# A change to a kernel

A Trainium2 kernel in Tile for eight cores. Each change is traced through the code before it is run; then its result is given, and at the end why.

## The inputs

From the reference program:

~~~python
kernel_name = 'mk_macaron_d2_jaxref_r8_be6ae6'
~~~

The reference program's inputs, by name, type and shape, before any split over the cores:

~~~text
L0_attn_x: bfloat16 [16, 512, 128]
L0_attn_WQ: bfloat16 [128, 128]
L0_attn_WK: bfloat16 [128, 128]
L0_attn_WV: bfloat16 [128, 128]
L0_ffn_Wg: bfloat16 [128, 8]
L0_ffn_bg: bfloat16 [8]
L0_ffn_W1: bfloat16 [8, 128, 512]
L0_ffn_b1: bfloat16 [8, 512]
L0_ffn_W2: bfloat16 [8, 512, 128]
L0_ffn_b2: bfloat16 [8, 128]
L1_attn_W_in: bfloat16 [512, 128]
L1_attn_conv_w1: bfloat16 [256, 4]
L1_attn_conv_b1: bfloat16 [256]
L1_attn_conv_w2: bfloat16 [256, 4]
L1_attn_conv_b2: bfloat16 [256]
L1_attn_conv_gates: bfloat16 [2]
L1_attn_W_x: bfloat16 [96, 256]
L1_attn_W_dt: bfloat16 [256, 64]
L1_attn_b_dt: bfloat16 [256]
L1_attn_A_log: bfloat16 [256, 16]
L1_attn_D_param: bfloat16 [256]
L1_attn_W_out: bfloat16 [128, 256]
L1_ffn_gate_w: bfloat16 [128, 8]
L1_ffn_w1: bfloat16 [8, 128, 512]
L1_ffn_b1: bfloat16 [8, 512]
L1_ffn_w2: bfloat16 [8, 512, 128]
L1_ffn_b2: bfloat16 [8, 128]
L1_ffn_gamma: bfloat16 [128]
L1_ffn_beta: bfloat16 [128]
~~~

## The kernel

This version passes the check below. Parts that the changes do not touch are left out, as marked.

~~~python
import concourse.bass as bass
import concourse.tile as tile
from concourse import mybir
from concourse.masks import make_identity
A = mybir.AluOpType
F = mybir.ActivationFunctionType
AX = mybir.AxisListType
BF = mybir.dt.bfloat16
FH = mybir.dt.float16
F32 = mybir.dt.float32
I32 = mybir.dt.int32
U32 = mybir.dt.uint32
CAP = 2458.0
EPS = 1e-5
NEG = -1.0e30
ALL = [list(range(8))]
def input_shard_spec():
    return {"L0_attn_x": (("core_a", "core_b", "hbm"), None, None)}
def kernel(tc, ins, outs):
    from contextlib import ExitStack
    nc = tc.nc
    V, S, G, PE, SP = nc.vector, nc.scalar, nc.gpsimd, nc.tensor, nc.sync
    out = outs[0]
    es = ExitStack()
    with es:
        cst = es.enter_context(tc.sbuf_pool(name="cst", bufs=1))
        wk = es.enter_context(tc.sbuf_pool(name="wk", bufs=2))
        w1p = es.enter_context(tc.sbuf_pool(name="w1p", bufs=1))
        htp = es.enter_context(tc.sbuf_pool(name="htp", bufs=6))
        f2p = es.enter_context(tc.sbuf_pool(name="f2p", bufs=5))
        hp = es.enter_context(tc.sbuf_pool(name="hp", bufs=3))
        hcp = es.enter_context(tc.sbuf_pool(name="hcp", bufs=2))
        dap = es.enter_context(tc.sbuf_pool(name="dap", bufs=8))
        ygp = es.enter_context(tc.sbuf_pool(name="ygp", bufs=2))
        mm = es.enter_context(tc.psum_pool(name="mm", bufs=2))
        yp = es.enter_context(tc.psum_pool(name="yp", bufs=2))
        ap_ = es.enter_context(tc.psum_pool(name="ac", bufs=2))
        mp = es.enter_context(tc.psum_pool(name="mp", bufs=2))
        dram = es.enter_context(tc.tile_pool(name="dr", bufs=1, space=bass.MemoryType.DRAM))
        pid = V.partition_id()
        xin = ins["L0_attn_x"]
        xb = [w1p.tile([128, 4, 128], BF, name=f"xk0{h}") for h in range(2)]
        for h in range(2):
            SP.dma_start(out=xb[h][:], in_=xin[h, :, :].rearrange("(p j) d -> p j d", j=4))
        def load(name, shape, ap, dt=BF):
            t = cst.tile(shape, dt, name=name)
            SP.dma_start(out=t[:], in_=ap)
            return t
# ... lines 49 to 54 left out
        def load_moe(i, pre, w1, b1, w2, b2):
            W1[i] = cst.tile([128, 8, 512], BF, name=f"W1_{i}")
            W2[i] = cst.tile([128, 8, 4, 128], BF, name=f"W2_{i}")
            b1b[i] = load(f"b1b{i}", [128, 8, 4], ins[b1][:, :].rearrange("e (p c) -> p e c", c=4))
            b2r[i] = cst.tile([32, 4, 128], BF, name=f"b2r{i}")
            G.memset(b2r[i][:], 0.0)
            for q in range(4):
                SP.dma_start(out=W1[i][:, 2 * q : 2 * q + 2, :], in_=ins[w1][2 * q : 2 * q + 2, :, :].rearrange("e d f -> d e f"))
                SP.dma_start(out=W2[i][:, 2 * q : 2 * q + 2, :, :], in_=ins[w2][2 * q : 2 * q + 2, :, :].rearrange("e (p c) d -> p e c d", c=4))
            for j in range(4):
                SP.dma_start(out=b2r[i][8 * j : 8 * j + 8, j, :], in_=ins[b2][:, :])
        load_moe(0, "L0", "L0_ffn_W1", "L0_ffn_b1", "L0_ffn_W2", "L0_ffn_b2")
        WQ = load("WQ", [128, 128], ins["L0_attn_WQ"][:, :])
        WK = load("WK", [128, 128], ins["L0_attn_WK"][:, :])
        WV = load("WV", [128, 128], ins["L0_attn_WV"][:, :])
# ... lines 70 to 83 left out
        idf = cst.tile([128, 128], F32, name="idf")
        make_identity(nc, idf[:])
        idb = cst.tile([128, 128], BF, name="idb")
        idh = cst.tile([128, 128], FH, name="idh")
        G.tensor_copy(out=idb[:], in_=idf[:])
        G.tensor_copy(out=idh[:], in_=idf[:])
        onesb = cst.tile([128, 128], BF, name="onesb")
        G.memset(onesb[:], 1.0)
        U = cst.tile([128, 128], BF, name="U")
        G.affine_select(out=U[:], in_=onesb[:], pattern=[[1, 128]], compare_op=A.is_gt, fill=0.0, base=0, channel_multiplier=-1)
        cmask = cst.tile([128, 128], BF, name="cmask")
        G.memset(cmask[:], 0.0)
        G.affine_select(out=cmask[:], in_=cmask[:], pattern=[[-1, 128]], compare_op=A.is_ge, fill=NEG, base=0, channel_multiplier=1)
        iota8 = cst.tile([128, 8], F32, name="iota8")
        G.iota(iota8[:], pattern=[[1, 8]], base=0, channel_multiplier=0, allow_small_or_imprecise_dtypes=True)
        rtab = cst.tile([128, 16], F32, name="rtab")
        G.memset(rtab[:, 0:8], 1.0)
        G.memset(rtab[:, 8:16], 0.0)
        rlt = cst.tile([128, 8], F32, name="rlt")
        V.tensor_copy(out=rlt[:], in_=rtab[:, bass.ds(8 - pid, 8)])
        def tof(src, shape, name):
            t = cst.tile(shape, F32, name=name)
            G.tensor_copy(out=t[:], in_=src[:])
            return t
# ... lines 108 to 112 left out
        x = [cst.tile([128, 4, 128], F32, name=f"x{h}") for h in range(2)]
        for h in range(2):
            G.tensor_copy(out=x[h][:], in_=xb[h][:])
        def rsqrt(v, n):
            y = wk.tile([128, n], F32, name="rs_y")
            t = wk.tile([128, n], F32, name="rs_t")
            V.tensor_scalar(out=y[:].bitcast(I32), in0=v[:].bitcast(I32), scalar1=1, scalar2=None, op0=A.arith_shift_right)
            V.tensor_scalar(out=y[:].bitcast(I32), in0=y[:].bitcast(I32), scalar1=-1.0, scalar2=float(0x5F3759DF), op0=A.mult, op1=A.add)
            for _ in range(2):
                V.scalar_tensor_tensor(out=t[:], in0=y[:], scalar=-0.5, in1=y[:], op0=A.mult, op1=A.mult)
                V.tensor_tensor(out=t[:], in0=t[:], in1=v[:], op=A.mult)
                V.scalar_tensor_tensor(out=y[:], in0=t[:], scalar=1.5, in1=y[:], op0=A.add, op1=A.mult)
            return y
        epsq = cst.tile([128, 2], F32, name="epsq")
        G.memset(epsq[:, 0:1], EPS)
        G.memset(epsq[:, 1:2], EPS * EPS)
        def ln(h, dt, double=False, act=False, src=None):
            src = x[h] if src is None else src
            st = wk.tile([128, 4, 6], F32, name="ln_st")
            mv = wk.tile([128, 4, 2], F32, name="ln_mv")
# ... lines 133 to 138 left out
            if act:
                r = wk.tile([128, n], F32, name="ln_ra")
                lv = wk.tile([128, n], F32, name="ln_lv")
# ... lines 142 to 145 left out
            else:
                ve = wk.tile([128, n], F32, name=f"ln_ve{n}")
# ... lines 148 to 152 left out
            xn = f2p.tile([128, 4, 128], F32, name="f2k") if dt == F32 else wk.tile([128, 4, 128], dt, name="xnh")
            for j in range(4):
                V.tensor_scalar(out=xn[:, j, :], in0=src[:, j, :], scalar1=mv[:, j, 0:1], scalar2=r[:, j : j + 1], op0=A.subtract, op1=A.mult)
            if double:
                ca = wk.tile([128, 4], F32, name="ln_ca")
                cbv = wk.tile([128, 4], F32, name="ln_cb")
# ... lines 159 to 165 left out
        def residual(h, res, eng):
            ca, cbv = res
            for j in range(4):
                eng.tensor_scalar(out=x[h][:, j, :], in0=x[h][:, j, :], scalar1=ca[:, j : j + 1], scalar2=cbv[:, j : j + 1], op0=A.mult, op1=A.add)
        def route(h, xf, i):
            ps = mp.tile([128, 4, 8], F32, name="mps")
            for j in range(4):
                PE.matmul(ps[:, j, :], lhsT=xf[:, j * 128 : (j + 1) * 128], rhs=Wg[i][:], start=True, stop=True)
            yield
            lg = wk.tile([128, 4, 8], F32, name="lg")
            if i == 0:
                V.tensor_tensor(out=lg[:], in0=ps[:], in1=bg0[:].unsqueeze(1).to_broadcast([128, 4, 8]), op=A.add)
            else:
                V.tensor_copy(out=lg[:], in_=ps[:])
            mx = wk.tile([128, 4, 8], F32, name="mx")
            mi = wk.tile([128, 4, 8], U32, name="mi")
            for j in range(4):
                V.max(out=mx[:, j, :], in_=lg[:, j, :])
                V.max_index(out=mi[:, j, :], in_max=mx[:, j, :], in_values=lg[:, j, :])
            yield
            idx = wk.tile([128, 4, 2], F32, name="idx")
            V.tensor_copy(out=idx[:], in_=mi[:, :, 0:2])
            oh = wk.tile([128, 4, 2, 8], BF, name=f"oh{h}")
            for k in range(2):
                V.tensor_tensor(out=oh[:, :, k, :], in0=iota8[:].unsqueeze(1).to_broadcast([128, 4, 8]), in1=idx[:, :, k : k + 1].to_broadcast([128, 4, 8]), op=A.is_equal)
            df = wk.tile([128, 4], F32, name=f"df{h}")
            V.tensor_tensor(out=df[:], in0=mx[:, :, 0], in1=mx[:, :, 1], op=A.subtract)
            yield
            return oh, df
        def halfgates(df):
            th = wk.tile([128, 4], F32, name="th")
            S.activation(th[:], df[:], F.Tanh, scale=0.5)
            g = wk.tile([128, 4, 2], F32, name="g")
            V.tensor_scalar(out=g[:, :, 0], in0=th[:], scalar1=0.25, scalar2=0.25, op0=A.mult, op1=A.add)
            V.tensor_scalar(out=g[:, :, 1], in0=th[:], scalar1=-0.25, scalar2=0.25, op0=A.mult, op1=A.add)
            return g
        def gates(oh, g, h):
            w = wk.tile([128, 4, 8], F32, name=f"w{h}")
            t = wk.tile([128, 4, 8], F32, name="wt")
            V.tensor_tensor(out=w[:], in0=oh[:, :, 0, :], in1=g[:, :, 0:1].to_broadcast([128, 4, 8]), op=A.mult)
            V.tensor_tensor(out=t[:], in0=oh[:, :, 1, :], in1=g[:, :, 1:2].to_broadcast([128, 4, 8]), op=A.mult)
            V.tensor_tensor(out=w[:], in0=w[:], in1=t[:], op=A.add)
            return w
        def gatesT(w, h):
            ps = mp.tile([32, 128], F32, name="mps")
            PE.transpose(ps[:], w[:].rearrange("p j e -> p (j e)"), idf[:])
            wT = wk.tile([32, 128], FH, name=f"wT{h}")
            V.tensor_copy(out=wT[:], in_=ps[:])
            return wT
        def capacity(ohs):
            cps = mp.tile([128, 16], F32, name="mps")
# ... lines 217 to 221 left out
            mine = wk.tile([128, 16], F32, name="cmine")
            V.tensor_copy(out=mine[:], in_=cps[:])
            every = wk.tile([128, 8, 16], F32, name="cevery")
            with tc.collective(replica_groups=ALL, shared_outs=[every[:]], sems=1) as cc:
                (recv,) = cc.sems
                inc = cc.remote_dma_broadcast_einops(every[:], mine[:], remote_sem=recv, repeat="R p f -> S p R f")
                cc.wait_inc(recv, 16, acquire=[every[:]])
            pos = []
            for h in range(2):
                pps = mp.tile([128, 4, 16], F32, name="mps")
                seq = []
                for jj in range(4):
                    seq.append((pps[:], U, ohs[h][:, jj, :, :].rearrange("p k e -> p (k e)").unsqueeze(1).to_broadcast([128, 4, 16])))
                if h == 1:
                    for jj in range(4):
                        seq.append((pps[:], onesb, ohs[0][:, jj, :, :].rearrange("p k e -> p (k e)").unsqueeze(1).to_broadcast([128, 4, 16])))
                for jj in range(3):
                    seq.append((pps[:, jj + 1 :, :], idb, ohs[h][:, jj, :, :].rearrange("p k e -> p (k e)").unsqueeze(1).to_broadcast([128, 3 - jj, 16])))
                for q, (o, l, r) in enumerate(seq):
                    PE.matmul(o, lhsT=l[:], rhs=r, start=(q == 0), stop=(q == len(seq) - 1), skip_group_check=True)
                ph = wk.tile([128, 4, 16], F32, name=f"pos{h}")
                V.tensor_copy(out=ph[:], in_=pps[:])
                pos.append(ph)
            em = wk.tile([128, 8, 16], F32, name="em")
            V.tensor_tensor(out=em[:], in0=every[:], in1=rlt[:].unsqueeze(2).to_broadcast([128, 8, 16]), op=A.mult)
            base = wk.tile([128, 16], F32, name="base")
            V.reduce_sum(out=base[:], in_=em[:].rearrange("p r k -> p k r"), axis=AX.X)
            tot = wk.tile([128, 8], F32, name="tot")
            V.reduce_sum(out=tot[:], in_=every[:, :, 0:8].rearrange("p r k -> p k r"), axis=AX.X)
            V.tensor_tensor(out=base[:, 8:16], in0=base[:, 8:16], in1=tot[:], op=A.add)
            thr = wk.tile([128, 16], F32, name="thr")
            V.tensor_scalar(out=thr[:], in0=base[:], scalar1=-1.0, scalar2=CAP, op0=A.mult, op1=A.add)
            res = []
            for h in range(2):
                kp = wk.tile([128, 4, 16], F32, name="kp")
                V.tensor_tensor(out=kp[:], in0=pos[h][:], in1=thr[:].unsqueeze(1).to_broadcast([128, 4, 16]), op=A.is_lt)
                o2 = wk.tile([128, 4, 2, 8], F32, name=f"ohk{h}")
                V.tensor_tensor(out=o2[:].rearrange("p j k e -> p j (k e)"), in0=kp[:], in1=ohs[h][:].rearrange("p j k e -> p j (k e)"), op=A.mult)
                res.append(o2)
            return res
        class Moe:
            def __init__(self, i, h, pool=True, wide=0, yact=False):
                self.yact = yact
                self.i, self.h, self.pool, self.wide = i, h, pool, wide
                self.out = None
                self.hT = {}
                self.acc = None
                self.pend, self.ypend = [], []
                self.w = None
                self.done1 = self.done2 = 0
            def prep(self, act=False, lnact=False, src=None):
                h, i = self.h, self.i
                self.xT = wk.tile([128, 512], FH, name=f"xT{h}")
                xn, res = yield from ln(h, F32, double=(i == 1), act=lnact, src=src)
                ps = mp.tile([128, 512], F32, name="mps")
                for j in range(4):
                    PE.transpose(ps[:, j * 128 : (j + 1) * 128], xn[:, j, :], idf[:])
                yield
                self.xf = xf = f2p.tile([128, 512], F32, name="f2k")
                if act:
                    if i == 1:
                        S.activation(self.xT[:], ps[:], F.Identity, scale=gaf[:, 0:1], bias=bef[:, 0:1])
                    else:
                        S.copy(self.xT[:], ps[:])
                if i == 1:
                    V.tensor_scalar(out=xf[:], in0=ps[:], scalar1=gaf[:, 0:1], scalar2=bef[:, 0:1], op0=A.mult, op1=A.add)
                else:
                    V.tensor_copy(out=xf[:], in_=ps[:])
                if not act:
                    V.tensor_copy(out=self.xT[:], in_=xf[:])
                if res is not None:
                    residual(h, res, V if not act else G)
                yield
            def route(self):
                self.oh, self.df = yield from route(self.h, self.xf, self.i)
            def th(self):
                self.g = halfgates(self.df)
            def gate(self, oh=None):
                self.w = gates(self.oh if oh is None else oh, self.g, self.h)
            def mm1(self, e, c0, c1):
                i = self.i
                if c0 == 0:
                    if self.wide == 2:
                        t = w1p.tile([128, 4, 512], FH, name=f"{'BC'[e // 4]}b{e % 4}")
                        self.hT[e] = [t[:, 0:2, :], t[:, 2:4, :]]
                    elif self.wide == 1 and e >= 6:
                        self.hT[e] = [dap.tile([128, 2, 512], FH, name="dA")[:] for _ in range(2)]
                    else:
                        t = htp.tile([128, 4, 512], FH, name="hT")
                        self.hT[e] = [t[:, 0:2, :], t[:, 2:4, :]]
                hT = self.hT[e]
                for c in range(c0, c1):
                    ps = mm.tile([128, 512], F32, name="mm1")
                    PE.matmul(ps[:], lhsT=W1[i][:, e, c::4], rhs=self.xT[:], start=True, stop=True)
                    S.activation(hT[c // 2][:, c % 2, :], ps[:], F.Gelu if i == 1 else F.Gelu_apprx_tanh, bias=b1[i][:, e, c : c + 1])
            def mm2(self, e, j0, j1):
                i, h = self.i, self.h
                hT = self.hT[e]
                if j0 == 0:
                    if self.w is None and len(self.ypend) >= 2:
                        self.y = ap_.tile([128, 4, 128], F32, name="acc")
                    else:
                        self.y = yp.tile([128, 4, 128], F32, name="y")
# ... lines 325 to 331 left out
            def gate_y(self):
                while self.ypend and self.w is not None:
                    e, y = self.ypend.pop(0)
                    yg = ygp.tile([128, 4, 128], FH, name="yg")
                    V.tensor_tensor(out=yg[:], in0=y[:], in1=self.w[:, :, e : e + 1].to_broadcast([128, 4, 128]), op=A.mult)
                    self.pend.append((e, yg))
                    if e == (5 if self.pool else 2):
                        self.wT = gatesT(self.w, self.h)
                    if self.ypend:
                        self.flush()
            def flush(self):
                while self.pend:
                    e, yg = self.pend.pop(0)
                    first = 6 if self.pool else 0
                    if e < first:
                        self.last = G.tensor_tensor(out=x[self.h][:], in0=x[self.h][:], in1=yg[:], op=A.add)
                        continue
                    if e == first:
                        self.acc = ap_.tile([128, 4, 128], F32, name="acc")
                    PE.matmul(self.acc[:], lhsT=idh[:], rhs=yg[:], start=(e == first), stop=(e == 7), skip_group_check=True)
                    if e == 6:
                        PE.matmul(self.acc[:], lhsT=self.wT[:], rhs=b2r[self.i][:], start=False, stop=False, skip_group_check=True)
            def finish(self):
                self.gate_y()
                self.flush()
                if self.out is None:
                    V.tensor_tensor(out=x[self.h][:], in0=x[self.h][:], in1=self.acc[:], op=A.add)
                else:
                    for u in range(2):
                        V.tensor_tensor(out=self.out[u][:].rearrange("p (j d) -> p j d", j=2), in0=x[self.h][:, 2 * u : 2 * u + 2, :], in1=self.acc[:, 2 * u : 2 * u + 2, :], op=A.add)
        fifo = []
        cur = [None]
        def half1(m):
            e, k = m.done1 // 2, m.done1 % 2
            m.mm1(e, 2 * k, 2 * k + 2)
            m.done1 += 1
            fifo.append((m, e, k))
        def pick(m, pri, early):
            cand = fifo if cur[0] is None else [t for t in fifo if t[0] is cur[0]]
            if cur[0] is None and pri is not None:
                cand = [t for t in fifo if t[0] is pri] + [t for t in fifo if t[0] is not pri]
            seen = set()
            for t in cand:
# ... lines 375 to 377 left out
                seen.add(id(q))
                if (q.w is None and not early) or (q.w is None and k == 0 and len(q.ypend) >= (4 if q.pool else 3)) or q.done1 < 2 * e + 2 or (q is m and q.done1 == 2 * e + 2):
                    if pri is None:
                        return None
                    continue
                fifo.remove(t)
                cur[0] = q if k == 0 else None
                return t
            return None
        def tick(m=None, side=None, n=1, fast=False, lagj=0, pri=None, early=False):
            first, second = [], []
            if m is not None and m.done1 < 16:
                e, k = m.done1 // 2, m.done1 % 2
                first = [(e, 2 * k), (e, 2 * k + 1)]
                m.done1 += 1
            for _ in range(2 if (len(fifo) > (3 if fast else 4) or m is None) else 1):
                t = pick(m, pri, early)
                if t is None:
                    break
                second += [(t[0], t[1], 2 * t[2]), (t[0], t[1], 2 * t[2] + 1)]
            if first:
                fifo.append((m, first[0][0], first[0][1] // 2))
            per = (len(second) + 1) // 2 if first else len(second)
            for u in range(2):
                if first:
                    m.mm1(first[u][0], first[u][1], first[u][1] + 1)
                for q, e, j in second[u * per : (u + 1) * per]:
                    q.mm2(e, j, j + 1)
                    if j == lagj:
                        q.gate_y()
                    if j == max(lagj + 1, 3 if m is not None else 1):
                        q.flush()
                    if j == 3 and e == 7:
                        q.finish()
            if side is not None:
                for _ in range(n):
                    next(side, None)
        def drain(m, side=None, n=1):
            while any(q is m for q, _, _ in fifo):
                tick(None, side, n)
        C, vaug, pT = {}, [], []
        def setup_attn():
            mps_ = mp.tile([128, 128], F32, name="mps")
            PE.matmul(mps_[:], lhsT=WQ[:], rhs=WK[:], start=True, stop=True)
            Mqk = C['Mqk'] = cst.tile([128, 128], FH, name="Mqk")
            V.tensor_copy(out=Mqk[:], in_=mps_[:])
            wtp = mp.tile([128, 128], BF, name="mps")
            PE.transpose(wtp[:], WV[:], idb[:])
            WVT = C['WVT'] = cst.tile([128, 128], BF, name="WVT")
            V.tensor_copy(out=WVT[:], in_=wtp[:])
            vaug[:] = [cst.tile([128, 4, 130], FH, name="vaug")] * 2
            pT[:] = [cst.tile([128, 4, 512], FH, name="pT")] * 2
            G.memset(vaug[0][:], 1.0)
            G.memset(pT[0][:], 0.0)
        def xT_nat(h, name, act=False):
            xn, _ = yield from ln(h, FH)
            ps = mp.tile([128, 512], FH, name="mps")
# ... lines 435 to 437 left out
            xT = wk.tile([128, 512], FH, name=name)
            o, i = xT[:].rearrange("d (p j) -> d j p", j=4), ps[:].rearrange("d (j p) -> d j p", j=4)
            if act:
                S.copy(o, i)
            else:
                V.tensor_copy(out=o, in_=i)
            return xT
        def attn_a(h, st):
            xT = yield from xT_nat(h, "xTn")
            qps = mp.tile([128, 512], F32, name="mps")
            PE.matmul(qps[:], lhsT=C["Mqk"][:], rhs=xT[:], start=True, stop=True)
            qT = hp.tile([128, 512], FH, name="hs")
            V.tensor_scalar(out=qT[:], in0=qps[:], scalar1=float(128.0**-0.5), scalar2=None, op0=A.mult)
            yield
            nm = wk.tile([128, 4], F32, name="snm")
            m4 = wk.tile([128, 4], F32, name="sm")
            st["ss"], st["nm"] = [], nm
            for i in range(4):
                n = (i + 1) * 128
                sp_ = mp.tile([128, 512], F32, name="mps")
                PE.matmul(sp_[:, 0:n], lhsT=qT[:, i * 128 : n], rhs=xT[:, 0:n], start=True, stop=False, skip_group_check=True)
                PE.matmul(sp_[:, i * 128 : n], lhsT=idb[:], rhs=cmask[:], start=False, stop=True, skip_group_check=True)
                z = hp.tile([128, 512], BF, name="db")
                V.tensor_scalar(out=z[:, 0:n], in0=sp_[:, 0:n], scalar1=0.0, scalar2=NEG, op0=A.is_equal, op1=A.mult)
                s = f2p.tile([128, 512], F32, name="f2k")
                V.tensor_tensor_reduce(out=s[:, 0:n], in0=sp_[:, 0:n], in1=z[:, 0:n], scale=1.0, scalar=-3.0e38, op0=A.add, op1=A.max, accum_out=m4[:, i : i + 1])
                G.tensor_scalar(out=nm[:, i : i + 1], in0=m4[:, i : i + 1], scalar1=-1.0, scalar2=None, op0=A.mult)
                st["ss"].append(s)
                yield
            vps = mp.tile([128, 4, 128], F32, name="mps")
# ... lines 468 to 471 left out
        def attn_b(h, st):
            ps = []
            for i in range(4):
                n = (i + 1) * 128
                p = dap.tile([128, 512], FH, name="dA")
                S.activation(p[:, 0:n], st["ss"][i][:, 0:n], F.Exp, bias=st["nm"][:, i : i + 1])
                ps.append(p)
            yield
            for i in range(4):
                n = (i + 1) * 128
                p = ps[i]
                tp = mp.tile([128, 4, 128], FH, name="mps")
# ... lines 484 to 487 left out
            for jj in range(2):
                ops = mp.tile([128, 2, 130], F32, name="mps")
# ... lines 490 to 493 left out
                ri = wk.tile([128, 2], F32, name="ri")
# ... lines 495 to 499 left out
        def setup_mamba():
# ... lines 501 to 505 left out
            dg = cst.tile([128, 2, 2, 4, 128], BF, name="dg")
            for k in range(2):
                for c in range(2):
                    for j in range(4):
                        G.tensor_scalar(out=dg[:, k, c, j, :], in0=idb[:], scalar1=cwf[k][:, c, j : j + 1], scalar2=None, op0=A.mult)
            dD = cst.tile([128, 2, 128], BF, name="dD")
            for c in range(2):
                G.tensor_scalar(out=dD[:, c, :], in0=idb[:], scalar1=Dpf[:, c : c + 1], scalar2=None, op0=A.mult)
            r["dg"], r["dD"] = dg, dD
            WinT = cst.tile([128, 4, 128], BF, name="WinT")
            tp = mp.tile([128, 4, 128], BF, name="mps")
            for c in range(4):
                PE.transpose(tp[:, c, :], Win[:, c, :], idb[:])
            V.tensor_copy(out=WinT[:], in_=tp[:])
            WxT = cst.tile([128, 2, 96], BF, name="WxT")
            tp = mp.tile([128, 2, 96], BF, name="mps")
            for c in range(2):
                PE.transpose(tp[:, c, :], Wx[:, c * 128 : (c + 1) * 128], idb[0:96, 0:96])
            V.tensor_copy(out=WxT[:], in_=tp[:])
            WdtT = cst.tile([64, 2, 128], BF, name="WdtT")
            tp = mp.tile([64, 2, 128], BF, name="mps")
            for c in range(2):
                PE.transpose(tp[:, c, :], Wdt[:, c, :], idb[:])
            V.tensor_copy(out=WdtT[:], in_=tp[:])
            WoT = cst.tile([128, 2, 128], BF, name="WoT")
            tp = mp.tile([128, 2, 128], BF, name="mps")
            for c in range(2):
                PE.transpose(tp[:, c, :], Wout[:, c * 128 : (c + 1) * 128], idb[:])
            V.tensor_copy(out=WoT[:], in_=tp[:])
            r.update(WinT=WinT, WxT=WxT, WdtT=WdtT, WoT=WoT)
            An = cst.tile([128, 2, 16], F32, name="An")
# ... lines 537 to 539 left out
            gm = cst.tile([128, 2], F32, name="gm")
            gmx = cst.tile([128, 1], F32, name="gmx")
# ... lines 542 to 544 left out
            gs = cst.tile([128, 1], F32, name="gs")
# ... lines 546 to 549 left out
            Wxg = cst.tile([128, 2, 2, 96], FH, name="Wxg")
# ... lines 551 to 553 left out
            r["xpad"] = [[cst.tile([128, 518], FH, name=f"xpad{h}{c}") for c in range(2)] for h in range(2)]
# ... lines 555 to 558 left out
        bcd = [dram.tile([32, 512], FH, name=f"bcd{h}") for h in range(2)]
        def evac(act, o, i):
            if act:
                S.copy(o, i)
            else:
                V.tensor_copy(out=o, in_=i)
        def mamba_1(h, r, m, act=False):
            m["xT"] = yield from xT_nat(h, "xTn", act)
            yield
            for c in range(2):
                ps = mp.tile([128, 512], F32, name="mps")
                PE.matmul(ps[:], lhsT=r["WinT"][:, c, :], rhs=m["xT"][:], start=True, stop=True)
                evac(act or c == 0, r["xpad"][h][c][:, 6:518], ps[:])
            yield
        def mamba_2(h, r, m):
            m["xc"], m["zs"], m["xk"] = [], [], []
            for c in range(2):
                xk = []
                for k in range(2):
                    ps = mp.tile([128, 512], F32, name="mps")
                    for j in range(4):
                        o = 6 - (3 - j) * (k + 1)
                        PE.matmul(ps[:], lhsT=r["dg"][:, k, c, j, :], rhs=r["xpad"][h][c][:, o : o + 512], start=(j == 0), stop=(j == 3))
                    t = w1p.tile([128, 512], FH, name=f"xk{k}{c}")
                    S.activation(t[:], ps[:], F.Silu, bias=r["cbf"][k][:, c : c + 1])
                    xk.append(t)
                m["xk"].append(xk)
            ps = mp.tile([96, 512], F32, name="mps")
            for q in range(4):
                PE.matmul(ps[:], lhsT=r["Wxg"][:, q % 2, q // 2, :], rhs=m["xk"][q // 2][q % 2][:], start=(q == 0), stop=(q == 3))
            bc = w1p.tile([96, 512], FH, name="bc")
            S.copy(bc[64:96, :], ps[64:96, :])
            SP.dma_start(out=bcd[h][:], in_=bc[64:96, :])
            V.tensor_copy(out=bc[0:64, :], in_=ps[0:64, :])
            m["dtl"] = bc[0:64, :]
            for c in range(2):
                ps = mp.tile([128, 512], F32, name="mps")
                PE.matmul(ps[:], lhsT=r["WinT"][:, 2 + c, :], rhs=m["xT"][:], start=True, stop=True)
                z = wk.tile([128, 512], FH, name=f"zs{c}")
                S.activation(z[:], ps[:], F.Silu)
                m["zs"].append(z)
            m["Bb"] = [w1p.tile([128, 4, 512], FH, name=f"Bb{q}") for q in range(4)]
            m["Cb"] = [w1p.tile([128, 4, 512], FH, name=f"Cb{q}") for q in range(4)]
            for q in range(4):
                SP.dma_start(out=m["Bb"][q][:], in_=bcd[h][4 * q : 4 * q + 4, :].partition_broadcast(128))
                SP.dma_start(out=m["Cb"][q][:], in_=bcd[h][16 + 4 * q : 20 + 4 * q, :].partition_broadcast(128))
        def mamba_3(h, r, m):
            for c in range(2):
                xk = m["xk"][c]
                xcc = wk.tile([128, 512], FH, name=f"xc{c}")
                V.tensor_scalar(out=xcc[:], in0=xk[0][:], scalar1=r["gm"][:, 0:1], scalar2=None, op0=A.mult)
                V.scalar_tensor_tensor(out=xcc[:], in0=xk[1][:], scalar=r["gm"][:, 1:2], in1=xcc[:], op0=A.mult, op1=A.add)
                m["xc"].append(xcc)
                yield
        def mamba_4(h, r, m, quick=False):
            m["dls"], m["dxs"], m["yz"] = [], [], []
            for c in range(2):
                ps = mp.tile([128, 512], F32, name="mps")
                PE.matmul(ps[:], lhsT=r["WdtT"][:, c, :], rhs=m["dtl"], start=True, stop=True)
                dl = wk.tile([128, 512], F32, name=f"dl{c}")
                S.activation(dl[:], ps[:], F.Softplus, bias=r["bdtf"][:, c : c + 1])
                dx = wk.tile([128, 512], BF, name=f"dx{c}")
                (V if quick and c == 0 else G).tensor_tensor(out=dx[:], in0=dl[:], in1=m["xc"][c][:], op=A.mult)
                m["dls"].append(dl)
                m["dxs"].append(dx)
        def scan_a(r, m, q):
            c, n = q // 8, (q % 8) * 2
            dA = dap.tile([128, 2, 512], BF, name="dA")
            for q2 in range(2):
                S.activation(dA[:, q2, :], m["dls"][c][:], F.Exp, scale=r["An"][:, c, n + q2 : n + q2 + 1])
            m.setdefault("dA", {})[q] = dA
        late = []
        def scan_late():
            while late:
                late.pop(0)()
        def scan_b(r, m, q, direct=False):
            c, n = q // 8, (q % 8) * 2
            if n == 0:
                m[f"yps{c}"] = ap_.tile([128, 512], F32, name="acc")
                PE.matmul(m[f"yps{c}"][:], lhsT=r["dD"][:, c, :], rhs=m["xc"][c][:], start=True, stop=False)
            yps = m[f"yps{c}"]
            dA = m["dA"].pop(q)
            db = hp.tile([128, 2, 512], BF, name="db")
            if direct:
                for q2 in range(2):
                    ps = mm.tile([128, 512], F32, name="mm1")
                    for c2 in range(2):
                        PE.matmul(ps[:], lhsT=r["WxT"][:, c2, 64 + n + q2 : 65 + n + q2].to_broadcast([128, 128]), rhs=m["xc"][c2][:], start=(c2 == 0), stop=(c2 == 1))
                    V.tensor_tensor(out=db[:, q2, :], in0=ps[:], in1=m["dxs"][c][:], op=A.mult)
            else:
                G.tensor_tensor(out=db[:], in0=m["dxs"][c][:].unsqueeze(1).to_broadcast([128, 2, 512]), in1=m["Bb"][n // 4][:, n % 4 : n % 4 + 2, :], op=A.mult)
            hs = hp.tile([128, 2, 512], BF, name="hs")
            for q2 in range(2):
                V.tensor_tensor_scan(out=hs[:, q2, :], data0=dA[:, q2, :], data1=db[:, q2, :], initial=0.0, op0=A.mult, op1=A.add)
                if q2 == 0:
                    scan_late()
            def cmul():
                hc = hcp.tile([128, 2, 512], BF, name="hc")
                (G if q % 3 == 1 else V).tensor_tensor(out=hc[:], in0=hs[:], in1=m["Cb"][n // 4][:, n % 4 : n % 4 + 2, :], op=A.mult)
                for q2 in range(2):
                    PE.matmul(yps[:], lhsT=idb[:], rhs=hc[:, q2, :], start=False, stop=(n + q2 == 15))
            late.append(cmul)
        def scan_end(m, c):
            t = w1p.tile([128, 512], BF, name=f"yz{c}")
            V.tensor_tensor(out=t[:], in0=m[f"yps{c}"][:], in1=m["zs"][c][:], op=A.mult)
            m["yz"].append(t)
        def mamba_b(h, r, m):
            ops = mp.tile([128, 4, 128], F32, name="mps")
            for j in range(4):
                for c in range(2):
                    PE.matmul(ops[:, j, :], lhsT=m["yz"][c][:, j::4], rhs=r["WoT"][:, c, :], start=(c == 0), stop=(c == 1))
            V.tensor_tensor(out=x[h][:], in0=ops[:], in1=x[h][:], op=A.add)
        def send(m, last):
            h = m.h
            for u in range(2):
                if last:
                    every = w1p.tile([128, 8, 256], BF, name=f"Bb{u}")
                else:
                    every = htp.tile([128, 8, 256], BF, name="hT")
                with tc.collective(replica_groups=ALL, shared_outs=[every[:]], sems=1) as cc:
                    (recv,) = cc.sems
                    cc.remote_dma_broadcast_einops(every[:], m.out[u][:], remote_sem=recv, repeat="R p f -> S p R f")
                    cc.wait_inc(recv, 16, acquire=[every[:]])
                SP.dma_start(
                    out=out[:, :, :].rearrange("(r b) (p j) d -> b p r j d", b=2, j=4)[h, :, :, 2 * u : 2 * u + 2, :].rearrange("p r j d -> p r (j d)"),
                    in_=every[:],
                )
        def run(*gens):
            gens = list(gens)
            while gens:
                for g in list(gens):
                    if next(g, gens) is gens:
                        gens.remove(g)
        def chain(*gens):
            for g in gens:
                yield from g
        def attention(h, st):
            yield from attn_a(h, st)
        warm = cst.tile([128, 1], F32, name="warm")
        V.memset(warm[:], 0.0)
        ACT, PEE, DVE = mybir.EngineType.Activation, mybir.EngineType.PE, mybir.EngineType.DVE
        A0, A1 = Moe(0, 0), Moe(0, 1)
        B0, B1 = Moe(0, 0, wide=2), Moe(0, 1, wide=1)
        C0, C1 = Moe(1, 0, pool=False, wide=2), Moe(1, 1, pool=False)
        D0, D1 = Moe(1, 0, pool=False), Moe(1, 1)
        for m in (D0, D1):
            m.out = [wk.tile([128, 256], BF, name=f"omine{u}") for u in range(2)]
        with tc.manual_schedule(engines={ACT}):
            with tc.manual_schedule(engines={PEE}):
                S.activation(warm[:], warm[:], F.Gelu_apprx_tanh)
                run(A0.prep(act=True, src=xb[0]), A1.prep(act=True, src=xb[1]))
                p = chain(A0.route(), A1.route())
                for _ in range(3):
                    tick(A0, p, 3)
                run(p)
                A0.th()
                A1.th()
                ohk = capacity([A0.oh, A1.oh])
                for _ in range(2):
                    tick(A0, early=True)
                for _ in range(2):
                    tick(A0, early=True, fast=True)
                A0.gate(ohk[0])
                A1.gate(ohk[1])
                A0.gate_y()
                A0.flush()
                while A0.done1 < 16:
                    tick(A0, fast=True)
                while any(q is A0 for q, _, _ in fifo):
                    tick(None)
                    tick(A1, fast=True)
            if True:
                setup_attn()
                st = {}
                p = attn_a(0, st)
                for _ in range(9):
                    tick(A1, p, 1)
                run(p)
                p = chain(attn_b(0, st), B0.prep(act=True))
                next(p)
                while A1.done1 < 16:
                    tick(A1, p, 2, fast=True)
                run(p)
                drain(A1)
                st1 = {}
                p = chain(attn_a(1, st1), B0.route())
                for _ in range(11):
                    tick(B0, p, 1)
                run(p)
                with tc.issue_after(A1.last.ins if hasattr(A1.last, 'ins') else A1.last):
                    r = setup_mamba()
                p = attn_b(1, st1)
                next(p)
                while B0.done1 < 16:
                    tick(B0, p, 2)
                run(p)
            with tc.manual_schedule(engines={PEE}):
                run(chain(B1.prep(act=True), B1.route()))
                half1(B1)
                B0.th()
                B1.th()
                ohk = capacity([B0.oh, B1.oh])
                for _ in range(2):
                    half1(B1)
                    tick(None, early=True, pri=B0)
                    tick(None, early=True, pri=B0)
                half1(B1)
                B0.gate(ohk[0])
                B1.gate(ohk[1])
                B0.gate_y()
                B0.flush()
                n = 0
                while any(q is B0 for q, _, _ in fifo):
                    tick(B1 if n % 2 == 0 else None, pri=B0)
                    n += 1
                p = chain(C0.prep(act=True), C0.route())
                next(p)
                for _ in range(4):
                    tick(B1, p, 1)
                for _ in range(2):
                    tick(C0, p, 1, fast=True, pri=C0)
                run(p)
                C0.th()
                C0.gate()
                while C0.done1 < 16:
                    tick(C0, fast=True, pri=C0)
                while any(q is C0 for q, _, _ in fifo):
                    tick(None, pri=C0)
                m0, m1 = {}, {}
                p = mamba_1(0, r, m0)
                while B1.done1 < 16:
                    tick(B1, p, 1, fast=True)
                run(p)
                while any(q is B1 for q, _, _ in fifo):
                    tick(None)
                mamba_2(0, r, m0)
            if True:
                q = chain(C1.prep(act=True), C1.route())
                run(mamba_3(0, r, m0))
                mamba_4(0, r, m0, True)
                ne = [0]
                def exps(upto):
                    while ne[0] <= min(upto, 31):
                        scan_a(r, (m0, m1)[ne[0] // 16], ne[0] % 16)
                        ne[0] += 1
                def step(g, **kw):
                    scan_b(r, (m0, m1)[g // 16], g % 16, **kw)
            with tc.manual_schedule(engines={DVE}):
                exps(0)
                step(0, direct=True)
                next(q), next(q), next(q)
                exps(1)
                step(1, direct=True)
                next(q), next(q)
                exps(3)
                tick(C1)
                step(2)
                run(q)
                C1.th()
                for _ in range(3):
                    tick(C1)
                step(3)
                C1.gate()
                for _ in range(4):
                    tick(C1, lagj=2)
                exps(9)
                for g in range(4, 8):
                    step(g)
                    tick(C1, lagj=2)
                    tick(C1, lagj=2)
                g = 8
                while any(q is C1 for q, _, _ in fifo):
                    tick(None, lagj=2)
                    tick(None, lagj=2)
                    step(g)
                    if g == 8:
                        scan_end(m0, 0)
                    g += 1
                exps(g + 3)
                p = mamba_1(1, r, m1, True)
                next(p), next(p), next(p)
                step(g)
                g += 1
                run(p)
                mamba_2(1, r, m1)
                step(g)
                g += 1
                run(mamba_3(1, r, m1))
                mamba_4(1, r, m1)
                print("g", g)
                while g < 16:
                    exps(g + 7)
                    step(g)
                    g += 1
                exps(g + 7)
                step(16)
                scan_end(m0, 1)
                exps(24)
                step(17)
                mamba_b(0, r, m0)
                exps(25)
                p = chain(D0.prep(act=True), D0.route())
                next(p), next(p), next(p), next(p)
                step(18)
                next(p), next(p)
                exps(26)
                step(19)
                next(p)
                tick(D0)
                tick(D0)
                step(20)
                run(p)
                tick(D0)
                D0.th()
                tick(D0)
                tick(D0)
                step(21)
                D0.gate()
                for g in range(22, 26):
                    tick(D0, lagj=2)
                    tick(D0, lagj=2)
                    tick(D0, lagj=2) if D0.done1 < 16 else None
                    step(g)
                    if g == 24:
                        scan_end(m1, 0)
                while D0.done1 < 16:
                    tick(D0, lagj=2)
                exps(31)
                g = 26
                while any(q is D0 for q, _, _ in fifo):
                    if g < 31:
                        step(g)
                        g += 1
                    tick(None, lagj=2)
                while g < 32:
                    step(g)
                    g += 1
                send(D0, False)
                scan_late()
                scan_end(m1, 1)
                mamba_b(1, r, m1)
                run(D1.prep(act=True))
                p = D1.route()
                for _ in range(4):
                    tick(D1, p, 1)
                run(p)
                D1.th()
                D1.gate()
                while D1.done1 < 16:
                    tick(D1, fast=True)
                drain(D1)
                send(D1, True)
~~~

## The check

Each version is built for the chip and then run in the instruction-level simulator with its race detector on. The run must end, and the outputs must be finite and agree with the reference within bounds. A version can fail by a data race, a semaphore race, a deadlock, NaN or inf, wrong values, a read of memory that it has not written, or a refusal by the build. The simulator fills memory that was never written with NaN and refuses most reads of bytes that still belong to an earlier tile. Tile gives a tile its slot at its first write; tiles of one tag take their slots in the order in which the code first writes them, while other ready work may be reordered; a deadlock over slots is found when the kernel is built.

## Change 1, to the kernel above

~~~diff
--- before.py
+++ after.py
@@ -29,7 +29,7 @@
         htp = es.enter_context(tc.sbuf_pool(name="htp", bufs=6))
         f2p = es.enter_context(tc.sbuf_pool(name="f2p", bufs=5))
         hp = es.enter_context(tc.sbuf_pool(name="hp", bufs=3))
-        hcp = es.enter_context(tc.sbuf_pool(name="hcp", bufs=2))
+        hcp = es.enter_context(tc.sbuf_pool(name="hcp", bufs=4))
         dap = es.enter_context(tc.sbuf_pool(name="dap", bufs=8))
         ygp = es.enter_context(tc.sbuf_pool(name="ygp", bufs=2))
         mm = es.enter_context(tc.psum_pool(name="mm", bufs=2))
@@ -615,7 +615,7 @@
             for c in range(2):
                 ps = mp.tile([128, 512], F32, name="mps")
                 PE.matmul(ps[:], lhsT=r["WdtT"][:, c, :], rhs=m["dtl"], start=True, stop=True)
-                dl = wk.tile([128, 512], F32, name=f"dl{c}")
+                dl = w1p.tile([128, 512], F32, name=f"dl{c}")
                 S.activation(dl[:], ps[:], F.Softplus, bias=r["bdtf"][:, c : c + 1])
                 dx = wk.tile([128, 512], BF, name=f"dx{c}")
                 (V if quick and c == 0 else G).tensor_tensor(out=dx[:], in0=dl[:], in1=m["xc"][c][:], op=A.mult)
@@ -627,16 +627,15 @@
             for q2 in range(2):
                 S.activation(dA[:, q2, :], m["dls"][c][:], F.Exp, scale=r["An"][:, c, n + q2 : n + q2 + 1])
             m.setdefault("dA", {})[q] = dA
-        late = []
+        late, accq = [], []
         def scan_late():
             while late:
                 late.pop(0)()
+        def acc_flush(keep=0):
+            while len(accq) > keep:
+                accq.pop(0)()
         def scan_b(r, m, q, direct=False):
             c, n = q // 8, (q % 8) * 2
-            if n == 0:
-                m[f"yps{c}"] = ap_.tile([128, 512], F32, name="acc")
-                PE.matmul(m[f"yps{c}"][:], lhsT=r["dD"][:, c, :], rhs=m["xc"][c][:], start=True, stop=False)
-            yps = m[f"yps{c}"]
             dA = m["dA"].pop(q)
             db = hp.tile([128, 2, 512], BF, name="db")
             if direct:
@@ -655,10 +654,17 @@
             def cmul():
                 hc = hcp.tile([128, 2, 512], BF, name="hc")
                 (G if q % 3 == 1 else V).tensor_tensor(out=hc[:], in0=hs[:], in1=m["Cb"][n // 4][:, n % 4 : n % 4 + 2, :], op=A.mult)
-                for q2 in range(2):
-                    PE.matmul(yps[:], lhsT=idb[:], rhs=hc[:, q2, :], start=False, stop=(n + q2 == 15))
+                def acc():
+                    if n == 0:
+                        m[f"yps{c}"] = ap_.tile([128, 512], F32, name="acc")
+                        PE.matmul(m[f"yps{c}"][:], lhsT=r["dD"][:, c, :], rhs=m["xc"][c][:], start=True, stop=False)
+                    for q2 in range(2):
+                        PE.matmul(m[f"yps{c}"][:], lhsT=idb[:], rhs=hc[:, q2, :], start=False, stop=(n + q2 == 15))
+                accq.append(acc)
             late.append(cmul)
-        def scan_end(m, c):
+            acc_flush(2)
+        def scan_end(m, c, keep=0):
+            acc_flush(keep)
             t = w1p.tile([128, 512], BF, name=f"yz{c}")
             V.tensor_tensor(out=t[:], in0=m[f"yps{c}"][:], in1=m["zs"][c][:], op=A.mult)
             m["yz"].append(t)
@@ -786,14 +792,16 @@
                     tick(None, pri=C0)
                 m0, m1 = {}, {}
                 p = mamba_1(0, r, m0)
+                next(p), next(p), next(p)
                 while B1.done1 < 16:
-                    tick(B1, p, 1, fast=True)
-                run(p)
+                    tick(B1, fast=True)
                 while any(q is B1 for q, _, _ in fifo):
                     tick(None)
+                run(p)
+                q = chain(C1.prep(act=True), C1.route())
+                next(q), next(q), next(q)
                 mamba_2(0, r, m0)
-            if True:
-                q = chain(C1.prep(act=True), C1.route())
+                next(q), next(q)
                 run(mamba_3(0, r, m0))
                 mamba_4(0, r, m0, True)
                 ne = [0]
@@ -803,108 +811,105 @@
                         ne[0] += 1
                 def step(g, **kw):
                     scan_b(r, (m0, m1)[g // 16], g % 16, **kw)
-            with tc.manual_schedule(engines={DVE}):
-                exps(0)
-                step(0, direct=True)
-                next(q), next(q), next(q)
-                exps(1)
-                step(1, direct=True)
-                next(q), next(q)
-                exps(3)
-                tick(C1)
-                step(2)
-                run(q)
-                C1.th()
-                for _ in range(3):
+                with tc.manual_schedule(engines={DVE}):
+                    exps(0)
+                    step(0, direct=True)
+                    exps(2)
+                    run(q)
+                    C1.th()
                     tick(C1)
-                step(3)
-                C1.gate()
-                for _ in range(4):
-                    tick(C1, lagj=2)
-                exps(9)
-                for g in range(4, 8):
-                    step(g)
-                    tick(C1, lagj=2)
-                    tick(C1, lagj=2)
-                g = 8
-                while any(q is C1 for q, _, _ in fifo):
-                    tick(None, lagj=2)
-                    tick(None, lagj=2)
-                    step(g)
-                    if g == 8:
-                        scan_end(m0, 0)
-                    g += 1
-                exps(g + 3)
-                p = mamba_1(1, r, m1, True)
-                next(p), next(p), next(p)
-                step(g)
-                g += 1
-                run(p)
-                mamba_2(1, r, m1)
-                step(g)
-                g += 1
-                run(mamba_3(1, r, m1))
-                mamba_4(1, r, m1)
-                print("g", g)
-                while g < 16:
-                    exps(g + 7)
+                    step(1)
+                    tick(C1)
+                    tick(C1)
+                    step(2)
+                    C1.gate()
+                    for _ in range(4):
+                        tick(C1, lagj=2)
+                    exps(7)
+                    step(3)
+                    for g in range(4, 8):
+                        for _ in range(3):
+                            if C1.done1 < 16:
+                                tick(C1, lagj=2)
+                        step(g)
+                    exps(12)
+                    g = 8
+                    while any(q is C1 for q, _, _ in fifo):
+                        tick(None, lagj=2)
+                        tick(None, lagj=2)
+                        step(g)
+                        g += 1
+                    print("g", g)
+                    p = mamba_1(1, r, m1, True)
+                    next(p), next(p), next(p)
                     step(g)
                     g += 1
-                exps(g + 7)
-                step(16)
-                scan_end(m0, 1)
-                exps(24)
-                step(17)
-                mamba_b(0, r, m0)
-                exps(25)
-                p = chain(D0.prep(act=True), D0.route())
-                next(p), next(p), next(p), next(p)
-                step(18)
-                next(p), next(p)
-                exps(26)
-                step(19)
-                next(p)
-                tick(D0)
-                tick(D0)
-                step(20)
-                run(p)
-                tick(D0)
-                D0.th()
-                tick(D0)
-                tick(D0)
-                step(21)
-                D0.gate()
-                for g in range(22, 26):
-                    tick(D0, lagj=2)
-                    tick(D0, lagj=2)
-                    tick(D0, lagj=2) if D0.done1 < 16 else None
+                    scan_end(m0, 0, 1)
+                    run(p)
+                    mamba_2(1, r, m1)
                     step(g)
-                    if g == 24:
-                        scan_end(m1, 0)
-                while D0.done1 < 16:
-                    tick(D0, lagj=2)
-                exps(31)
-                g = 26
-                while any(q is D0 for q, _, _ in fifo):
-                    if g < 31:
+                    g += 1
+                    exps(15)
+                    run(mamba_3(1, r, m1))
+                    mamba_4(1, r, m1)
+                    while g < 16:
+                        exps(g + 7)
                         step(g)
                         g += 1
-                    tick(None, lagj=2)
-                while g < 32:
-                    step(g)
-                    g += 1
-                send(D0, False)
-                scan_late()
-                scan_end(m1, 1)
-                mamba_b(1, r, m1)
-                run(D1.prep(act=True))
-                p = D1.route()
-                for _ in range(4):
-                    tick(D1, p, 1)
-                run(p)
-                D1.th()
-                D1.gate()
-                while D1.done1 < 16:
-                    tick(D1, fast=True)
-                drain(D1)
-                send(D1, True)
+                    exps(g + 7)
+                    step(16)
+                    step(17)
+                    scan_end(m0, 1, 1)
+                    exps(25)
+                    step(18)
+                    mamba_b(0, r, m0)
+                    p = chain(D0.prep(act=True), D0.route())
+                    next(p), next(p), next(p)
+                    step(19)
+                    next(p), next(p)
+                    exps(26)
+                    tick(D0)
+                    run(p)
+                    tick(D0)
+                    step(20)
+                    tick(D0)
+                    D0.th()
+                    tick(D0)
+                    tick(D0)
+                    step(21)
+                    D0.gate()
+                    for g in range(22, 27):
+                        for _ in range(3):
+                            if D0.done1 < 16:
+                                tick(D0, lagj=2)
+                        step(g)
+                        if g == 25:
+                            scan_end(m1, 0, 1)
+                    while D0.done1 < 16:
+                        tick(D0, lagj=2)
+                    exps(31)
+                    g = 27
+                    while any(q is D0 for q, _, _ in fifo):
+                        if g < 31:
+                            step(g)
+                            g += 1
+                        tick(None, lagj=2)
+                        tick(None, lagj=2)
+                    while g < 32:
+                        step(g)
+                        g += 1
+                    send(D0, False)
+                    scan_late()
+                    scan_end(m1, 1)
+                    mamba_b(1, r, m1)
+                    run(D1.prep(act=True))
+                    p = D1.route()
+                    for _ in range(4):
+                        tick(D1, p, 1)
+                    run(p)
+                    D1.th()
+                    D1.gate()
+                    while D1.done1 < 16:
+                        tick(D1, fast=True)
+                    drain(D1)
+                    send(D1, True)
~~~

### Trace

1. The hunks in order.
 - `hcp` bufs 2→4 (tag "hc", 2048 B per partition each).
 - `dl{c}` moves from `wk` (bufs 2) to `w1p` (bufs 1), 2048 B each, two tags.
 - `scan_b`: the PSUM tile `yps{c}` (tag "acc", `ap_` bufs 2) and its matmuls move into a closure `acc`, queued in `accq`; `acc_flush(2)` ends each step.
 - `scan_end` gains `keep`.
 - The end of the PE block: `mamba_1(0)` is advanced three times, B1 drained, then finished; `q` starts before `mamba_2(0)`. `if True:` goes, so everything after it, including the DVE block, nests inside the manual PE block.
 - The step/tick/exps order is rewritten; only `step(0)` stays direct.

2. Space. `hcp` grows by 2·2048 = 4096 B. `dl` shrinks from 2 tags·2 slots·2048 = 8192 B to 4096 B. Net growth is 0.

3. Is a `dl` slot overwritten too early? The second halves' writer is `mamba_4(1, ...)`: `S.activation(dl[:], ...)`. The old readers are `scan_a` for entries 0 to 15, on ACT. `exps(15)` now stands before `mamba_4(1, r, m1)`, and ACT is under manual order. The other reader, the `dx` product, is in `mamba_4(0)`. Tile tracks that release. Entries 16 and up read m1's `dls`, first at `exps(18)`, after `mamba_4(1)`. Closed by `exps(15)`.

4. How many steps does the C1 drain loop run? Three ticks occur before `C1.gate()`, and `pick` refuses while `w` is None, so fifo holds 3. Each later tick takes one and adds one, since 3 is not above 4. Four ticks bring `done1` to 7; g=4,5,6 add three each, giving 16; g=7 adds none. Halves 0 to 12 are consumed; 13, 14, 15 remain. The first `tick(None)` takes two, the second takes the last and calls `finish` at e=7, j=3. One `step(8)` follows, so g=9 on exit. (Lines 375 to 377 of `pick` are left out; only its printed conditions are used.)

5. Does `scan_end(m0, 0, 1)` read a complete sum? `step(g)` runs `cmul(g-1)` through `scan_late`, appending acc(g-1), then keeps two. After `step(9)` accq is [7, 8]; `acc_flush(1)` runs acc7, whose second matmul has `n + q2 == 15`, so stop is set. The read follows it. acc8 stays queued and concerns `yps1`.
 For `scan_end(m0, 1, 1)`: after `step(17)` accq is [15, 16]; acc15 runs. For `scan_end(m1, 0, 1)` after `step(25)`: [23, 24]; acc23 runs. For the last, `scan_late()` runs cmul(31), then keep=0 flushes everything. All four sums are complete. The closures bind `m`, `c`, `n` and `hc` per call, so acc16 uses m1.

6. Do two "acc" slots suffice, now that PE is in program order? C1's `acc` is opened by flushing e=0 before `step(3)`; m0's yps0 opens in acc0, flushed at `step(3)`. Both are live until C1 finishes before `step(8)`. yps1 would open at acc8, flushed at `step(11)`: C1.acc is read by then and yps0 was read after `step(9)`. m1's yps0 opens at acc16 in `step(19)`, after yps1 of m0 was read following `step(17)`. D0.acc takes the other slot after `step(21)`. m1's yps1 opens at acc24 in `step(27)`, after yps0 was read following `step(25)`. Never three live; no slot waits on a later PE instruction.

7. hc slots. In `step(g)`, cmul(g-1) writes its hc while accs g-3 and g-2 wait: three live, then acc(g-3) runs. Four slots hold. hs has at most two live before `scan_late` (g and g-1), against 3.

8. dA, 8 slots: is ACT ever blocked on a later DVE step that needs later ACT work? `exps(7)` with 0 to 2 consumed: 5 live. `exps(12)` after `step(7)`: 5. `exps(15)` after `step(10)`: 5. At g=11 `exps(18)`: entries 11 to 18, exactly 8. At g=16 `exps(23)`: 16 to 23, 8. `exps(25)` after `step(17)`: 8. `exps(26)` after `step(19)`; `step(26)` ends the for loop; `exps(31)` follows: 5. Each step's entry is produced earlier: `step(1)`, `step(2)` by `exps(2)`, `step(8)` to `step(10)` by `exps(12)`.

9. `Bb`/`Cb` have one slot each, and `mamba_2(1)` writes m1's while steps 10 to 15 still read m0's. The write is an SP DMA into a new tile of the tag. Tile's release depends on all accessors of the old tile, those emitted later included, and SP is not a manually ordered engine. Does a manual engine need that DMA too soon? Its first consumer is `step(16)`; steps 10 to 15 need only m0's tiles. `mamba_3(1)` and `mamba_4(1)` read xk and bc, not Bb. No cycle. The non-direct `step(1)` now reads `m["Bb"][0]`, loaded in `mamba_2(0)` earlier, a tracked dependency.

10. `mps`, 2 slots, with manual PE. `q` advanced three times can hold at most one transpose bank, and `mamba_2(0)` opens each `ps` and evacuates it before the next: two live. During the B1 ticks the suspended `mamba_1(0)` may hold one while `gatesT` uses one. `mamba_4` evacuates each `ps` at once. Lines 435 to 437 of `xT_nat` are left out, but one `ps` is printed there. All evacuating reads stand in program order.

11. Generators and data order. `next(p)` three times on `mamba_1` was already done for half 1 with the same yields; C1's five advances and D0's five do not exceed the earlier counts of 5 and 7. C1.prep reads x[1] after the B1 drain loop, whose `finish` wrote it; `mamba_1(0)` reads x[0] after C0's drain. `C1.th()` follows `run(q)`. D0.prep follows `mamba_b(0)`, and yz0, yz1 of m0 are read there before m1's writes.

12. D0: five ticks before its gate, so fifo is 5 and the next tick takes two; from then 4 are held. `done1` reaches 16 at g=25. The remaining four halves go through one pair of `tick(None)`, after `step(27)`; the last loop finishes to 31 before `send`.

13. New operands: the engines of all moved instructions are unchanged, PE writing PSUM and no GpSimd operand in PSUM. The Trainium skill's page on PSUM states that a group's first matmul clears bits for the bank; each yps is a bank of its own tile, and its dD matmul with start=True is still first.

14. Weighing: no fault was found. The riskiest new access is the early-kept `scan_end` read of yps; `acc_flush(keep)` placed after steps 9, 17 and 25 closes it, and `exps(15)` closes the single `dl` slot. The remaining risk is PE's manual order over the whole second half, for which program order shows no cycle. The forecast is a pass.

Verdict before the run: it passes the check (chance of passing: 83 in 100).

### Result

The version passed the check.

## Why change 1 passed

A near version deadlocked:

~~~text
concourse.bass_interp.DeadlockException: Deadlock detected!
Tile acc_3637 (needed by I-3638, InstMatmult from kernel.py::641) is waiting for a slot of tag 'acc' (without tag= or offset=, a tile's tag is its name) of pool 'ac' (bufs=2); all of that tag's slots are held by acc_3270, acc_3514.
Tile db_3780 (needed by I-3781, InstTensorTensor from kernel.py::652) is waiting for a slot of tag 'db' (without tag= or offset=, a tile's tag is its name) of pool 'hp' (bufs=3); all of that tag's slots are held by db_3694, db_3716, db_3771.
If the tiles on a line above must be live at the same time, raise bufs= for their tag or give some of them another tag.
[cut]
~~~

From that version to this one:

~~~diff
--- before.py
+++ after.py
@@ -637,8 +637,4 @@
         def scan_b(r, m, q, direct=False):
             c, n = q // 8, (q % 8) * 2
-            if n == 0:
-                m[f"yps{c}"] = ap_.tile([128, 512], F32, name="acc")
-                PE.matmul(m[f"yps{c}"][:], lhsT=r["dD"][:, c, :], rhs=m["xc"][c][:], start=True, stop=False)
-            yps = m[f"yps{c}"]
             dA = m["dA"].pop(q)
             db = hp.tile([128, 2, 512], BF, name="db")
@@ -660,6 +656,9 @@
                 (G if q % 3 == 1 else V).tensor_tensor(out=hc[:], in0=hs[:], in1=m["Cb"][n // 4][:, n % 4 : n % 4 + 2, :], op=A.mult)
                 def acc():
+                    if n == 0:
+                        m[f"yps{c}"] = ap_.tile([128, 512], F32, name="acc")
+                        PE.matmul(m[f"yps{c}"][:], lhsT=r["dD"][:, c, :], rhs=m["xc"][c][:], start=True, stop=False)
                     for q2 in range(2):
-                        PE.matmul(yps[:], lhsT=idb[:], rhs=hc[:, q2, :], start=False, stop=(n + q2 == 15))
+                        PE.matmul(m[f"yps{c}"][:], lhsT=idb[:], rhs=hc[:, q2, :], start=False, stop=(n + q2 == 15))
                 accq.append(acc)
             late.append(cmul)
~~~

The tightest place is the "acc" tag, two slots, around `step(24)`. By then `m1`'s `yps0`, opened for `step(16)`, is unread, and `D0.acc`, opened after `D0.gate()`, lives until `D0.finish`. `yps1` must therefore not open before `yps0` is read.

The near version opened it at the top of `scan_b(24)`: its dD matmul needs a third slot. With PE under manual order, `acc(21)`, `acc(22)` and `acc(23)`, which complete `yps0`, stand behind that matmul, and `scan_end(m1, 0, 1)` needs them. The message fits: `acc_3637`, needed by an InstMatmult, waits while `acc_3270` and `acc_3514` hold both slots; counted from the diff's `-637` header, line 641 is that dD matmul, and by the order of the code the three are `yps1`, `yps0` and `D0.acc`. The waiting `db_3780` is likely a consequence: DVE stalls and the `db` tiles stay held.

Here `acc()` opens `yps1` under `if n == 0:`. `acc_flush(2)` first runs it in `step(27)`, after `scan_end(m1, 0, 1)` has followed `step(25)`, so a slot is free.

The kernel before the change opened `yps` early too, but there only DVE, and ACT from the outer block, were in manual order: PE could run other ready work while the matmul waited. The rule comes from the code, the message and the checker's statement on slots. The deadlock gives no program, so nothing reaches a chip.

The trace in hindsight. The forecast was right. Step 6 decided it: it counted `m1`'s `yps1` as opening "in `step(27)`" after the read following `step(25)`, and "Never three live" holds on recount. Steps 4, 5, 7, 8 and 12 recount correctly. Step 13 is too broad in saying that engines are unchanged: `step(1)` lost `direct=True`, so its `db` product went from DVE to GpSimd; both its inputs are in SBUF, so the step's conclusion on PSUM holds. Step 14 named the `scan_end` read as the riskiest access, whereas the near version broke at slot order, which step 6 had already closed. Step 10 rested on lines left out of `ln` and `xT_nat`, and step 11 on their yields; the result settles, for the simulator, those advances and step 9's release of `Bb` and `Cb`.

To carry over. To carry over, when accumulation is deferred behind a queue and its engine is put in program order: check at each opening of an accumulator that, of the older holders of its tag, fewer than the tag has slots still need instructions that stand later on that engine before they are completed and read.
